# A change to a kernel

A Trainium2 kernel in raw Bass. Each change is traced through the code before it is run; then its result is given, and at the end why.

## The inputs

From the reference program:

~~~python
kernel_name = 'mk_adaln_ffn_d1_seqx_r2_156cc9'
~~~

The reference program's inputs, by name, type and shape:

~~~text
x: float32 [8, 512, 1024]
cond_1: float32 [8, 1]
L0_cond_Wq: float32 [1024, 1024]
L0_cond_Wk: float32 [1024, 1024]
L0_cond_Wv: float32 [1024, 1024]
L0_cond_Wo: float32 [1024, 1024]
L0_ffn_weight: float32 [1024, 1024]
L0_ffn_bias: float32 [1024]
~~~

## The kernel

This version passes the check below. Parts that the changes do not touch are left out, as marked.

~~~python
import concourse.bass as bass
from concourse import mybir
from contextlib import ExitStack
F32 = mybir.dt.float32
F32R = mybir.dt.float32r
BF16 = mybir.dt.bfloat16
ALU = mybir.AluOpType
ACT = mybir.ActivationFunctionType
AX = mybir.AxisListType
P = 128
B, S, D = 8, 512, 1024
DH = 64
KT = D // P
HG = 4
NG = D // DH // HG
EG = HG * DH
# ... lines 17 to 22 left out
MAGIC = 12582912.0
TILES = B * S // P
def due(value):
    return not isinstance(value, int) or value > 0
def apart(eng, passed):
    eng.sem_inc(passed, 1)
def adaln_ffn_kernel(nc, x, xT, cond, wq, wk, wv, wo, wf, bias, out):
# ... lines 30 to 32 left out
    with ExitStack() as ctx:
        def sb(name, shape, dt, scope=ctx):
            return scope.enter_context(nc.sbuf_tensor(name, shape, dt))
        def sem(name):
            return ctx.enter_context(nc.semaphore(name))
# ... lines 38 to 42 left out
        alpha = sb("alpha", [P, 3], F32)
# ... lines 44 to 50 left out
        HALF = D // 2
        CH = KT // 2
# ... lines 53 to 56 left out
        v_tmp = sb("v_tmp", [P, 4, HALF], F32, v_ctx)
        wv_last = sb("wv_last", [P, 3, 2, CH * HALF], F32R, v_ctx)
        xv = sb("xv", [P, 7, 2, CH * P], F32R, v_ctx)
        v_out = sb("v_out", [P, 2, D // DH // 2, 2, DH], F32R, v_ctx)
        v_ctx.close()
        WP = KT * EG
# ... lines 63 to 67 left out
        w_raw_all = sb("w_raw", [P, 2 * WP], F32)
        w_raw = [w_raw_all[:, i * WP:(i + 1) * WP].rearrange("p (k e) -> p k e", e=EG) for i in range(2)]
# ... lines 70 to 98 left out
        proj_ps = [ctx.enter_context(nc.psum_tensor(f"proj_ps{i}", [P, S], F32)) for i in range(2)]
        s_ps = [ctx.enter_context(nc.psum_tensor(f"s_ps{i}", [P, S], F32)) for i in range(2)]
        wf_totals = s_ps[0][:, S - KT:S]
        t_ps = [ctx.enter_context(nc.psum_tensor(f"t_ps{i}", [P, S], F32)) for i in range(2)]
        o_ps = [ctx.enter_context(nc.psum_tensor(f"o_ps{i}", [P, S], F32)) for i in range(2)]
# ... lines 104 to 110 stand in the diff
        x_in = [sem(f"x_in{i}") for i in range(4)]
        x_hi_done = sem("x_hi_done")
        x_lo_done = [sem(f"x_lo_done{i}") for i in range(2)]
# ... lines 114 to 116 left out
        proj_lo_done = sem("proj_lo_done")
# ... lines 118 to 125 left out
        pt_hi_done = sem("pt_hi_done")
        pt_lo_done = sem("pt_lo_done")
        pv_done = sem("pv_done")
# ... lines 129 to 142 stand in the diff
                pe.wait_ge(wqk_lo_done, g * 4 + gi + 1)
            if gi == 0:
                pe.wait_ge(x_lo_done[k % 2], it * (KT // 2) + k // 2 + 1)
            col = slice(n * P, (n + 1) * P)
# ... lines 147 to 149 left out
            for i, (l, r) in enumerate(passes):
                mm = pe.matmul(out, l, r, start=(k == 0 and i == 0), stop=(k == KT - 1 and i == 2))
            if gi == NPROJ - 1:
                mm.then_inc(x_free, 1)
            elif k == KT - 1:
                mm.then_inc(proj_done, 1)
        def proj_ready(eng, it, gi):
            if gi == NPROJ - 1:
                eng.wait_ge(x_free, it * KT + KT)
            else:
                if due(count := it * (NPROJ - 1) + gi + 1):
                    eng.wait_ge(proj_done, count)
        def halves(gi):
            _, blk = groups[gi]
            return [(2 * blk, slice(0, DH), slice(DH, P)), (2 * blk + 1, slice(DH, P), slice(0, DH))]
        def evac_hi(act, it, gi):
            kind, n = groups[gi]
            bank = proj_ps[gi % 2]
            proj_ready(act, it, gi)
            if due(count := (it - 1) * UNITS + (n + 1) * 2 * QT):
                act.wait_ge(s_done, count)
            if kind == "q":
                act.wait_ge(scale_ready, it + 1)
            for head, src, _ in halves(gi):
                if kind == "q":
                    act.activation(q_st[src, head, :], bank[src, :], ACT.Copy,
                                   scale=q_scale[src, 0:1]).then_inc(proj_hi_done, 1)
                else:
                    if head % 2 == 0:
                        if due(count := it * 32):
                            act.wait_ge(k_swapped[n], count)
                    act.activation(k_st[src, head, :], bank[src, :], ACT.Copy).then_inc(proj_hi_done, 1)
        def evac_lo(dve, it, gi):
            kind, n = groups[gi]
            bank = proj_ps[gi % 2]
            for i, (head, src, dst) in enumerate(halves(gi)):
                if due(count := it * NEV + EVAC[gi] - 1 + i):
                    dve.wait_ge(proj_hi_done, count)
                if kind == "q":
                    dve.scalar_tensor_tensor(out=q_st[dst, head, :], in0=bank[src, :], scalar=q_scale[src, 0:1],
                                             in1=q_st[src, head, :].bitcast(F32), op0=ALU.mult,
                                             op1=ALU.subtract).then_inc(proj_lo_done, 1)
                else:
# ... lines 193 to 199 stand in the diff
        def scores(pe, it, u):
            h, qt = divmod(u, QT)
# ... lines 202 to 207 stand in the diff
            q = q_st[:, h, qt * P:(qt + 1) * P]
            pe.matmul(s_ps[u % 2][:, 0:w], q, k_sw[:, h, 0:w], start=True, stop=False)
            pe.matmul(s_ps[u % 2][:, 0:w], q, k_st[:, h, 0:w], start=False, stop=True).then_inc(s_done, 1)
        def mask_max(dve, it, u):
# ... lines 212 to 215 left out
            if due(count := n - 3):
                dve.wait_ge(t_done, count)
            apart(dve, max_may_start)
            dve.tensor_tensor_reduce(prob[:, u % 4, 0:w], s_ps[u % 2][:, 0:w], mask[:, S - w:S], 1.0,
                                     -MASKED, ALU.add, ALU.min, row_min[:, u % 4:u % 4 + 1]).then_inc(max_done, 1)
# ... lines 221 to 230 left out
        def normalise(pool, it, u):
# ... lines 232 to 234 left out
            pool.tensor_tensor(prob[:, u % 4, 0:w], prob[:, u % 4, 0:w],
                               row_inv[:, u % 4:u % 4 + 1].broadcast_to([P, w]), ALU.mult).then_inc(norm_done, 1)
        def transpose(pe, it, u):
# ... lines 238 to 242 left out
            for kb in range(qt + 1):
                mm = pe.transpose(t_ps[u % 2][:, kb * P:(kb + 1) * P], prob[:, u % 4, kb * P:(kb + 1) * P],
                                  ident[:, :])
            mm.then_inc(t_done, 1)
        def pt_view(buf, qt):
            return buf[:, 0:qt + 1, qt * P:(qt + 1) * P]
        def pt_high(act, it, u):
# ... lines 250 to 255 left out
            act.activation(pt_view(pt_hi[h % 2], qt), t_ps[u % 2][:, 0:(qt + 1) * P]
                           .rearrange("p (k q) -> p k q", q=P), ACT.Copy).then_inc(pt_hi_done, 1)
        def pt_low(dve, it, u):
# ... lines 259 to 261 left out
            dve.tensor_tensor(pt_view(pt_lo[h % 2], qt), t_ps[u % 2][:, 0:(qt + 1) * P]
                              .rearrange("p (k q) -> p k q", q=P), pt_view(pt_hi[h % 2], qt).bitcast(F32),
                              ALU.subtract).then_inc(pt_lo_done, 1)
        def times_v(pe, it, h):
# ... lines 266 to 268 left out
            for kb in range(QT):
                q0 = kb * P
                v = v_st[:, kb, h, :]
                for part in (pt_lo, pt_hi):
                    mm = pe.matmul(o_ps[h % 2][:, q0:S], v, part[h % 2][:, kb, q0:S],
                                   start=(kb == 0 and part is pt_lo), stop=(kb == QT - 1 and part is pt_hi))
            mm.then_inc(pv_done, 1)
        def o_lower(act, it, h):
# ... lines 277 to 280 left out
            act.activation(o_low[dst, :], o_ps[h % 2][DH:P, :], ACT.Copy).then_inc(o_low_done, 1)
        def o_add(dve, it, h):
# ... lines 283 to 287 left out
            dve.tensor_tensor(o_sum[h // 2][dst, :], o_ps[h % 2][0:DH, :], o_low[dst, :],
                              ALU.add).then_inc(o_sum_done[h % 2], 1)
        def store_o(sp, it, g, b, blk):
            for parity in range(2):
                sp.wait_ge(o_sum_done[parity], it * NBLK + blk + 2)
            row = g * NBLK + blk
            sp.dma_start(oT[bass.ds(row, 1), :, bass.ds(b, 1), :].rearrange("a p b s -> p (a b s)"), o_sum[blk][:, :]).then_inc(o_out[blk], 16)
        def load_x(sp, it, b):
            for half in x_lo_done:
                if due(count := it * (KT // 2)):
                    sp.wait_ge(half, count)
            for n, arrived in enumerate(x_in):
                ks = slice(n * KT // 4, (n + 1) * KT // 4)
                sp.dma_start(x_raw[:, ks, :], xT[bass.ds(b, 1), :, ks, :].rearrange("a p k s -> p (a k) s"))\
                  .then_inc(arrived, 16)
        def x_high(act, it, k):
            if k % 2 == 0:
                act.wait_ge(x_in[k // 2], (it + 1) * 16)
            if isinstance(it, int) and it == 0:
                act.wait_ge(v_product_done, V_LAST + 3)
            if due(count := (it - 1) * KT + k + 1):
                act.wait_ge(x_free, count)
            act.activation(x_hi[:, k, :], x_raw[:, k, :], ACT.Copy).then_inc(x_hi_done, 1)
        def x_low(eng, it, k):
            if isinstance(it, int) and it == 0:
                eng.wait_ge(v_product_done, V_LAST + 4)
            eng.wait_ge(x_hi_done, it * KT + k + 1)
            eng.tensor_tensor(x_lo[:, k, :], x_raw[:, k, :], x_hi[:, k, :].bitcast(F32),
                              ALU.subtract).then_inc(x_lo_done[k % 2], 1)
        def batch_scale(dve, it, b):
# ... lines 318 to 324 stand in the diff
        def load_v(sp, it, g, b, h):
            if due(count := it * HG - HG + h + 1):
                sp.wait_ge(pv_done, count)
            sp.dma_start(v_st[:, :, h, :].bitcast(F32), v_scr[bass.ds(b, 1), :, :, g, h, :].rearrange("a t p d -> p (a t) d"))\
              .then_inc(v_in[h], 16)
        def load_w(sp, g):
# ... lines 331 to 341 stand in the diff
                eng.tensor_tensor(w_lo[w][:, :, cols], w_raw[w][:, :, cols], w_hi[w][:, :, cols].bitcast(F32),
                                  ALU.subtract).then_inc(wqk_lo_done, 1)
# ... lines 344 to 350 stand in the diff
                    eng.wait_ge(proj_done, it * (NPROJ - 1) + gi + 1)
                eng.activation(w_hi[w][:, :, cols], w_raw[w][:, :, cols], ACT.Copy).then_inc(wqk_hi_done, 1)
        y_ps = [proj_ps, s_ps]
# ... lines 354 to 358 left out
        wf_in = [sem(f"wf_in{i}") for i in range(2)]
        wf_abs_done = sem("wf_abs_done")
        wf_q_done = sem("wf_q_done")
        wf_total = sem("wf_total")
        wf_stored = [sem(f"wf_stored{i}") for i in range(2)]
        wf_q_in = sem("wf_q_in")
        wf_chain = sem("wf_chain")
# ... lines 366 to 388 left out
        def wo_high(act, k):
# ... lines 390 to 394 left out
            act.activation(wo_hi[k], wo_raw[k % 2], ACT.Copy).then_inc(wo_hi_done, 1)
# ... lines 396 to 399 left out
        def load_o(sp, t, p):
# ... lines 401 to 406 left out
            sp.dma_start(o_raw[p].rearrange("p (k s) -> p k s", s=P),
                         oT.rearrange("k p b s -> p k (b s)")[:, :, bass.ds(t * P, P)]).then_inc(o_in[p], 16)
        def o_high(eng, t, p):
            if due(count := (t - p) * 8 + 16):
                eng.wait_ge(o_in[p], count)
            if isinstance(t, int) and t < 2:
                eng.wait_ge(x_free, STEPS * KT)
                eng.activation(o_hi[p], o_raw[p], ACT.Copy).then_inc(o_hi_done, 1)
# ... lines 415 to 419 left out
        def o_low_part(eng, t, p):
            eng.wait_ge(o_hi_done, t + 1)
            eng.tensor_tensor(o_lo[p], o_raw[p], o_hi[p].bitcast(F32), ALU.subtract).then_inc(o_lo_done, 1)
# ... lines 423 to 425 left out
        def attention_out(pe, t, p, half, k):
            first = isinstance(t, int) and t < 2
            if half == 0 and k == 0:
# ... lines 429 to 432 left out
                elif t == 0:
                    pe.wait_ge(proj_lo_done, STEPS * NEV)
# ... lines 435 to 440 left out
            for i, (a, b) in enumerate(((o_lo, wo_hi), (o_hi, wo_lo), (o_hi, wo_hi))):
                mm = pe.matmul(y_ps[p][half][:, :], a[p][:, o], b[k][:, w],
                               start=(k == 0 and i == 0), stop=(k == KT - 1 and i == 2))
            if k == KT - 1:
                mm.then_inc(y_done, 1)
# ... lines 446 to 448 left out
        def quantise(dve, t, p):
# ... lines 450 to 475 left out
            dve.tensor_scalar(y_q[p], y_int[:, :], MAGIC, None, ALU.subtract).then_inc(yq_done, 1)
            dve.tensor_scalar(stats[:, sc:sc + 1], stats[:, sc:sc + 1], alpha[:, 0:1], None, ALU.mult)\
               .then_inc(q_chain, 1)
        def transpose_y(pe, t, p):
# ... lines 480 to 485 left out
            for k in range(KT):
                mm = pe.transpose(yt_ps[:, k * P:(k + 1) * P], y_q[p][:, k * P:(k + 1) * P], identb[:, :])
            mm.then_inc(yt_done, 1)
# ... lines 489 to 494 left out
        def ternary(pe, t, p):
# ... lines 496 to 503 left out
            for half in range(2):
                w = slice(half * HALF, (half + 1) * HALF)
                for k in range(KT):
                    mm = pe.matmul(f_ps[half][:, :], yt_q[:, p, k, :], wf_q[:, k, w],
                                   start=(k == 0), stop=(k == KT - 1))
            mm.then_inc(f_done, 1)
        def load_tile(sp, t, p):
            if isinstance(t, int) and t < 2:
                sp.wait_ge(pv_done, STEPS * HG)
            else:
                if due(count := t - 1):
                    sp.wait_ge(x_bias_done, count)
            sp.dma_start(x_tile[:, p, :], x[bass.ds(t * P, P), :]).then_inc(x_tile_in[p], 16)
        def add_bias(pool, t, p):
            if isinstance(t, int) and t == 0:
                pool.wait_ge(bias_in, 16)
            if due(count := (t - p) * 8 + 16):
                pool.wait_ge(x_tile_in[p], count)
            if due(count := t - 1):
                pool.wait_ge(res_done, count)
            pool.tensor_tensor(x_bias[:, p, :], x_tile[:, p, :], bias_bc[:, :], ALU.add).then_inc(x_bias_done, 1)
        def finish(dve, t, p):
# ... lines 526 to 528 left out
            if due(count := (t - p) * 8 + 1):
                dve.wait_ge(out_done[p], count)
            for half in range(2):
                w = slice(half * HALF, (half + 1) * HALF)
                r = dve.scalar_tensor_tensor(out=res[:, p, w], in0=f_ps[half][:, :],
                                             scalar=stats[:, 3 * p + 2:3 * p + 3], in1=x_bias[:, p, w],
                                             op0=ALU.mult, op1=ALU.add)
            r.then_inc(res_done, 1)
        def store(sp, t, p):
            sp.wait_ge(res_done, t + 1)
            sp.dma_start(out[bass.ds(t * P, P), :], res[:, p, :]).then_inc(out_done[p], 16)
        def pairs(eng, body, end=TILES // 2):
            with eng.Fori(1, end) as i:
# ... lines 542 to 552 stand in the diff
        wv_in = [sem(f"wv_in{i}") for i in range(len(V_PIECES))]
        wv_hi_done = sem("wv_hi_done")
        wv_lo_done = sem("wv_lo_done")
        wv_sum_done = sem("wv_sum_done")
        ws_hi_done = sem("ws_hi_done")
        ws_lo_done = {c: sem(f"ws{c}_lo_done") for c in (S4, S2, S1, S3)}
# ... lines 559 to 564 stand in the diff
        v_ur_done = sem("v_ur_done")
        v_sum_done = sem("v_sum_done")
        v_hi_done = sem("v_hi_done")
        v_lo_done = sem("v_lo_done")
        v_stored = [sem(f"v_stored{i}") for i in range(2)]
        def wv_view(c, part):
            return (wv_first if c < 4 else wv_last)[:, c % 4, part, :].rearrange("p (k e) -> p k e", e=HALF)
        def wv_quad(i, j):
            return wv_raw[:, j * CH:(j + 1) * CH, i * HALF:(i + 1) * HALF]
        def xv_quad(n, i, j):
            return xv_raw[:, n % 2, j, i * CH * P:(i + 1) * CH * P]
        V_TMP_A, V_TMP_U, V_TMP_R, V_TMP_P = range(4)
# ... lines 577 to 589 stand in the diff
                  .then_inc(xv_in[n % 2], 16)
        def load_xv_first(sp, i):
            for j in range(2):
                sp.dma_start(xv_quad(0, i, j).rearrange("p (k s) -> p k s", s=P),
                             xT[0, :, i * CH:(i + 1) * CH, 2 * j * P:(2 * j + 1) * P]).then_inc(xv_first_in[i], 16)
        def load_wv(sp, i):
            for k in range(*V_PIECES[i]):
# ... lines 597 to 603 stand in the diff
        def wv_split(eng, k, low):
            for i, c in enumerate((A11, A21_PLAIN) if k < CH else (A12, A22)):
                raw = wv_raw[:, k, i * HALF:(i + 1) * HALF]
                if low:
                    eng.wait_ge(wv_hi_done, 2 * k + i + 1)
                    eng.tensor_tensor(wv_view(c, 1)[:, k % CH, :], raw, wv_view(c, 0)[:, k % CH, :].bitcast(F32),
                                      ALU.subtract).then_inc(wv_lo_done, 1)
                else:
                    eng.activation(wv_view(c, 0)[:, k % CH, :], raw, ACT.Copy).then_inc(wv_hi_done, 1)
        WV_SUM_PLACE = {S1: (1, 1), S3: (1, 0), S2: (0, 0), S4: (0, 1)}
        WV_SUM_COUNT = {S1: 1, S3: 2, S2: 3, S4: 4}
        WS_HI_COUNT = {S4: 1, S2: 2, S1: 3, S3: 4}
        def wv_sums(dve):
            a11, a12, a21, a22 = wv_quad(0, 0), wv_quad(0, 1), wv_quad(1, 0), wv_quad(1, 1)
            dve.wait_ge(wv_lo_done, 2 * KT)
            dve.tensor_tensor(a22, a21, a22, ALU.add).then_inc(wv_sum_done, 1)
            dve.tensor_tensor(a21, a11, a21, ALU.subtract).then_inc(wv_sum_done, 1)
            dve.wait_ge(wv_sum_done, 2)
            dve.tensor_tensor(a11, a22, a11, ALU.subtract).then_inc(wv_sum_done, 1)
            dve.wait_ge(wv_sum_done, 3)
            dve.tensor_tensor(a12, a12, a11, ALU.subtract).then_inc(wv_sum_done, 1)
# ... lines 625 to 651 stand in the diff
                                  ALU.subtract).then_inc(xv_lo_done, 1)
# ... lines 653 to 670 stand in the diff
            pool.wait_ge(xv_lo_done, base + B22 + 1)
            pool.wait_ge(xv_sum_done, done + 2)
            pool.tensor_tensor(b22, b22, b11, ALU.subtract).then_inc(xv_sum_done, 1)
# ... lines 674 to 709 stand in the diff
                pe.wait_ge(v_copy_done, done + 1)
            elif c == S1:
                bank = bank_z
                pe.wait_ge(v_sum_done, done + 1)
            elif c == S3:
                bank = bank_x[n % 2]
                pe.wait_ge(v_copy_done, done + 2)
            else:
                bank = bank_z
                pe.wait_ge(v_copy_done, done + 3)
            for k in range(CH):
                ks = slice(k * P, (k + 1) * P)
                for m, (xp, wp) in enumerate(((1, 0), (0, 1), (0, 0))):
                    mm = pe.matmul(bank[:, :], xv[:, c, xp, ks], wv_view(c, wp)[:, k, :],
                                   start=(k == 0 and m == 0 and c not in (S2, S3)), stop=(k == CH - 1 and m == 2),
                                   skip_group_check=(c in (S2, S3)))
# ... lines 726 to 764 stand in the diff
        def v_low(dve, n, q):
            dve.wait_ge(v_hi_done, 4 * n + q + 1)
            dve.tensor_tensor(v_out[:, q % 2, :, 1, :], v_source(n, q), v_out[:, q % 2, :, 0, :].bitcast(F32),
# ... lines 768 to 774 stand in the diff
            sp.dma_start(wf_tmp[n % 2], wf[:, n % KT, :]).then_inc(wf_in[n % 2], 16)
        def wf_abs(act, k):
            act.wait_ge(wf_in[k % 2], (k // 2 + 1) * 16)
            act.activation(wf_tmp[k % 2], wf_tmp[k % 2], ACT.Abs, accum_out=wf_sums[:, k:k + 1])\
               .then_inc(wf_abs_done, 1)
        def wf_add_partitions(pe):
            pe.wait_ge(wf_abs_done, KT)
            pe.wait_ge(v_lo_done, 4)
            pe.matmul(wf_totals, ones[:, :], wf_sums[:, :], start=True, stop=True).then_inc(wf_total, 1)
        def wf_scale(dve):
            dve.wait_ge(wf_total, 1)
            dve.tensor_reduce(alpha[:, 2:3], wf_totals, AX.X, ALU.add).then_inc(wf_chain, 1)
            dve.wait_ge(wf_chain, 1)
            dve.tensor_scalar(alpha[:, 0:1], alpha[:, 2:3], 1.0 / (D * D), EPS, ALU.mult, ALU.max)\
               .then_inc(wf_chain, 1)
# ... lines 790 to 805 stand in the diff
        def load_wf_q(sp):
            sp.wait_ge(wqk_lo_done, 4 * NG)
            sp.dma_start(wf_q, wf_scr).then_inc(wf_q_in, 16)
        def v_sp(sp):
# ... lines 810 to 813 left out
                load_wv(sp, i)
            load_xv(sp, 1)
            sp.dma_start(cond_bc[:, :], cond.rearrange("b a -> a b").broadcast_to([P, B])).then_inc(cond_in, 16)
# ... lines 817 to 828 stand in the diff
                    load_wf(sp, 1)
                    load_w(sp, 0)
                if WF_ABS_FROM <= n < WF_ABS_FROM + KT // 2:
                    for k in range(2):
                        load_wf(sp, 2 * (n - WF_ABS_FROM) + 2 + k)
                if WF_FROM <= n < WF_FROM + KT:
                    k = n - WF_FROM
# ... lines 836 to 848 stand in the diff
                v_product(pe, n, S4)
                v_product(pe, n, A12)
                v_product(pe, n, S2)
                v_product(pe, n, S1)
                v_product(pe, n, S3)
                v_product(pe, n, A22)
        def v_act(act):
# ... lines 856 to 883 stand in the diff
                    for gi in range(4):
                        split_w_qk(act, -1, 0, gi, False)
                xv_split(act, n + 1, B22, False)
                xv_split(act, n + 1, B21, False)
                v_high(act, n, 0)
                v_copy(act, n, V_TMP_U)
                if n == PAIRS - 1:
                    for k in range(KT):
                        x_high(act, 0, k)
                xv_split(act, n + 1, T2, False)
                v_copy(act, n, V_TMP_R)
                xv_split(act, n + 1, T1, False)
                xv_split(act, n + 1, T3, False)
                v_high(act, n, 1)
                v_high(act, n, 2)
                v_copy(act, n, V_TMP_P)
                xv_split(act, n + 1, T4, False)
                v_high(act, n, 3)
                if WF_ABS_FROM <= n < WF_ABS_FROM + KT // 2:
                    for k in range(2):
                        wf_abs(act, 2 * (n - WF_ABS_FROM) + k)
# ... lines 905 to 934 stand in the diff
                    split_w_qk(dve, -1, 0, 1, True)
# ... lines 936 to 941 stand in the diff
                    split_w_qk(dve, -1, 0, 3, True)
# ... lines 943 to 948 stand in the diff
                if n == PAIRS - 1:
                    x_low(dve, 0, 4)
                    x_low(dve, 0, 6)
                v_low(dve, n, 1)
                v_low(dve, n, 2)
# ... lines 954 to 966 stand in the diff
                v_ur(pool, n)
            for k in range(3, KT, 2):
# ... lines 969 to 983 left out
        def pe_step(pe, old, now, nxt, qk_for=None, late_for=None, last=False):
            o, n, g = old and old[0], now and now[0], now and now[1]
            def J(gi, *ks):
                if now:
                    for k in ks:
                        project(pe, n, g, gi, k)
            def S(u):
                if u >= 6 and old:
                    scores(pe, o, u)
                elif u < 6 and now:
# ... lines 994 to 1045 left out
            J(2, 2, 3)
            YY(6)
            S(15)
# ... lines 1049 to 1055 stand in the diff
            PV(2)
            J(2, 6)
            S(1)
# ... lines 1059 to 1077 left out
        def act_step(act, old, now, nxt, qk_for=None, late_for=None, last=False):
            o, n, x = old and old[0], now and now[0], nxt and nxt[0]
# ... lines 1080 to 1172 left out
        def dve_step(dve, old, now, nxt, qk_for=None, late_for=None, last=False):
            o, n, x = old and old[0], now and now[0], nxt and nxt[0]
            ending = last and not now
            def M(u):
                if u >= 6 and old:
                    mask_max(dve, o, u)
                elif u < 6 and now:
                    mask_max(dve, n, u)
            def I(u):
                if u >= 5 and old:
                    invert(dve, o, u)
                elif u < 5 and now:
                    invert(dve, n, u)
            def L(u):
                if u >= 2 and old:
                    pt_low(dve, o, u)
                elif u < 2 and now:
# ... lines 1190 to 1196 left out
            def X(*ks):
                if nxt:
                    for k in ks:
# ... lines 1200 to 1202 left out
                    split_w_qk(dve, n, qk_for, gi, True)
            def WO(k):
                if ending:
# ... lines 1206 to 1211 stand in the diff
            if now and old:
                x_low(dve, n, 6)
            WO(2)
# ... lines 1215 to 1258 left out
            OA(2)
            if ending:
                quantise(dve, 0, 0)
# ... lines 1262 to 1269 stand in the diff
            L(15)
            X(0)
            I(2)
# ... lines 1273 to 1287 left out
        def pool_step(pool, old, now, nxt, qk_for=None, late_for=None, last=False):
            o, n, x = old and old[0], now and now[0], nxt and nxt[0]
# ... lines 1290 to 1306 left out
        def sp_step(sp, old, now, nxt, qk_for=None, late_for=None, last=False):
# ... lines 1308 to 1336 left out
            if now and not old:
                for slot in v_stored:
                    sp.wait_ge(slot, PAIRS * 2 * 16)
# ... lines 1340 to 1352 left out
        def _(sp):
# ... lines 1354 to 1366 left out
            for blk in range(NBLK):
                sp.wait_ge(o_out[blk], STEPS * 16 + 1)
# ... lines 1369 to 1413 left out
        def _(pool):
# ... lines 1415 to 1423 left out
            pool.affine_select(out=mask[:, S - P:S], in_=mask[:, S - P:S], compare_op=ALU.is_ge, fill=-MASKED,
                               base=0, pattern=[[-1, P]], channel_multiplier=1).then_inc(fills, 1)
# ... lines 1426 to 1458 left out
~~~

## The check

Each version is built for the chip and then run in the instruction-level simulator with its race detector on. The run must end, and the outputs must be finite and agree with the reference within bounds. A version can fail by a data race, a semaphore race, a deadlock, NaN or inf, wrong values, a read of memory that it has not written, or a refusal by the build. The simulator fills memory that was never written with NaN and refuses most reads of bytes that still belong to an earlier tile.

## Change 1, to the kernel above

~~~diff
--- before.py
+++ after.py
@@ -104,7 +104,7 @@
         const_ready = sem("const_ready")
         cond_in = sem("cond_in")
         scale_ready = sem("scale_ready")
-        w_in = [sem(f"w{n}_in") for n in "qk"]
+        w_in = [sem(f"w{n}_in") for n in "kq"]
         v_in = [sem(f"v_in{h}") for h in range(HG)]
         wqk_hi_done = sem("wqk_hi_done")
         wqk_lo_done = sem("wqk_lo_done")
@@ -129,14 +129,14 @@
         o_low_done = sem("o_low_done")
         o_sum_done = [sem(f"o_sum_done{i}") for i in range(2)]
         o_out = [sem(f"o_out{i}") for i in range(NBLK)]
-        groups = [("q", 0), ("k", 0), ("q", 1), ("k", 1)]
+        groups = [("k", 0), ("q", 0), ("k", 1), ("q", 1)]
         NPROJ = len(groups)
         EVAC = [2, 4, 6, 8]
         NEV = EVAC[-1]
         def project(pe, it, g, gi, k):
             kind, n = groups[gi]
             bank = proj_ps[gi % 2]
-            w = "qkv".index(kind)
+            w = "kq".index(kind)
             if k == 0:
                 if due(count := it * NEV + (EVAC[gi - 2] if gi >= 2 else EVAC[gi + NPROJ - 2] - NEV)):
                     pe.wait_ge(proj_lo_done, count)
@@ -193,7 +193,7 @@
                     dve.tensor_tensor(k_st[dst, head, :], bank[src, :], k_st[src, head, :].bitcast(F32),
                                       ALU.subtract).then_inc(proj_lo_done, 1)
         def swap_k(sp, it, blk):
-            sp.wait_ge(proj_lo_done, it * NEV + EVAC[2 * blk + 1])
+            sp.wait_ge(proj_lo_done, it * NEV + EVAC[2 * blk])
             heads = slice(2 * blk, 2 * blk + 2)
             sp.dma_start(k_sw[0:DH, heads, :].bitcast(F32), k_st[DH:P, heads, :].bitcast(F32)).then_inc(k_swapped[blk], 16)
             sp.dma_start(k_sw[DH:P, heads, :].bitcast(F32), k_st[0:DH, heads, :].bitcast(F32)).then_inc(k_swapped[blk], 16)
@@ -202,6 +202,7 @@
             n = it * UNITS + u
             if u % (2 * QT) == 0:
                 pe.wait_ge(k_swapped[h // 2], (it + 1) * 32)
+                pe.wait_ge(proj_lo_done, it * NEV + EVAC[h // 2 * 2 + 1])
             if due(count := n - 1):
                 pe.wait_ge(max_done, count)
             w = (qt + 1) * P
@@ -318,7 +319,7 @@
             if isinstance(it, int) and it == 0:
                 dve.wait_ge(cond_in, 16)
             else:
-                if due(count := (it - 1) * NEV + EVAC[2]):
+                if due(count := (it - 1) * NEV + EVAC[3]):
                     dve.wait_ge(proj_lo_done, count)
             dve.tensor_scalar(q_scale[:, 0:1], cond_bc[:, bass.ds(b, 1)], 4.0, -float(DH) ** -0.5,
                               ALU.min, ALU.mult).then_inc(scale_ready, 1)
@@ -331,11 +332,11 @@
             if due(count := 4 * g):
                 sp.wait_ge(wqk_lo_done, count)
             for n in range(2):
-                sp.dma_start(w_raw[n][:, :, :], (wq, wk)[n][bass.ds(g, 1), :, :, :]
+                sp.dma_start(w_raw[n][:, :, :], (wk, wq)[n][bass.ds(g, 1), :, :, :]
                              .rearrange("a p k e -> p (a k) e")).then_inc(w_in[n], 16)
         def split_w_qk(eng, it, g, gi, low):
             kind, blk = groups[gi]
-            w = "qkv".index(kind)
+            w = "kq".index(kind)
             cols = slice(blk * P, (blk + 1) * P)
             if low:
                 eng.wait_ge(wqk_hi_done, g * 4 + gi + 1)
@@ -344,7 +345,7 @@
             else:
                 eng.wait_ge(w_in[w], (g + 1) * 16)
                 if isinstance(it, int) and it < 0:
-                    eng.wait_ge(v_product_done, V_LAST + (1 if kind == "q" else 2))
+                    eng.wait_ge(v_product_done, V_LAST + w + 1)
                 elif gi == NPROJ - 1:
                     eng.wait_ge(x_free, it * KT + KT)
                 else:
@@ -542,11 +543,12 @@
                 for p in range(2):
                     body(i * 2 + p, p)
         PAIRS = TILES // 2
-        V_LAST = 7 * (PAIRS - 2)
+        PLAIN = 2
+        V_LAST = 7 * (PAIRS - PLAIN - 1)
         A11, S4, A12, S2, S1, S3, A22 = range(7)
         B11, B22, B21, T2, T1, T3, T4 = range(7)
         A21_PLAIN = S3
-        B_PLAIN = [[T2, T1], [T3, T4]]
+        B_PLAIN = [[[T2, T1], [T3, T4]], [[B11, B21], [B22, T2]]]
         V_PIECES = [(0, 1), (1, 2), (2, 4), (4, 6), (6, 8)]
         xv_in = [sem(f"xv_in{i}") for i in range(2)]
         xv_first_in = [sem(f"xv_first_in{i}") for i in range(2)]
@@ -559,6 +561,7 @@
         xv_hi_done = sem("xv_hi_done")
         xv_lo_done = sem("xv_lo_done")
         xv_sum_done = sem("xv_sum_done")
+        v_half_done = sem("v_half_done")
         v_plain_done = sem("v_plain_done")
         v_product_done = sem("v_product_done")
         v_copy_done = sem("v_copy_done")
@@ -577,13 +580,14 @@
         bank_x, bank_w, bank_z = o_ps, t_ps[0], t_ps[1]
         V_RESULT = [(0, 0, V_TMP_A), (1, 1, V_TMP_R), (1, 0, V_TMP_U), (0, 1, V_TMP_P)]
         V_RESULT_PLAIN = [(0, 0), (0, 1), (1, 0), (1, 1)]
-        def plain_bank(j, i):
-            return (s_ps, proj_ps)[j][i]
+        PLAIN_BANKS = [s_ps + proj_ps, [bank_x[0], bank_w, bank_z, bank_x[1]]]
+        def xv_count(n):
+            return 4 * n if n < PLAIN else 4 * PLAIN + 7 * (n - PLAIN)
+        def v_first(n):
+            return 4 * (n - PLAIN)
         def load_xv(sp, n):
-            if n == 2:
-                sp.wait_ge(xv_lo_done, 4)
-            elif n > 2:
-                sp.wait_ge(xv_lo_done, 4 + 7 * (n - 2))
+            if n >= 2:
+                sp.wait_ge(xv_lo_done, xv_count(n - 1))
             for j in range(2):
                 t = (n % 2 + 2 * j) * P
                 sp.dma_start(xv_raw[:, n % 2, j, :].rearrange("p (k s) -> p k s", s=P), xT[n // 2, :, :, t:t + P])\
@@ -597,7 +601,7 @@
                 sp.dma_start(wv_raw[:, k, :].rearrange("p (g e) -> p g e", e=EG), wv[:, :, k, :].rearrange("g p e -> p g e"))\
                   .then_inc(wv_in[i], 16)
         def store_v(sp, n, q):
-            j, i = V_RESULT_PLAIN[q] if n == 0 else V_RESULT[q][:2]
+            j, i = V_RESULT_PLAIN[q] if n < PLAIN else V_RESULT[q][:2]
             sp.wait_ge(v_lo_done, 4 * n + q + 1)
             sp.dma_start(v_scr[n // 2, n % 2 + 2 * j, :, 2 * i:2 * i + 2, :, :].rearrange("p g h d -> p (g h d)"),
                          v_out[:, q % 2, :, :, :].rearrange("p h a d -> p (h a d)").bitcast(F32)).then_inc(v_stored[q % 2], 16)
@@ -625,27 +629,32 @@
         def ws_high(act, c):
             act.wait_ge(wv_sum_done, WV_SUM_COUNT[c])
             if c == A21_PLAIN:
-                act.wait_ge(v_plain_done, 4)
+                act.wait_ge(v_plain_done, 4 * PLAIN)
             act.activation(wv_view(c, 0), wv_quad(*WV_SUM_PLACE[c]), ACT.Copy).then_inc(ws_hi_done, 1)
         def ws_low(eng, c):
             eng.wait_ge(ws_hi_done, WS_HI_COUNT[c])
             eng.tensor_tensor(wv_view(c, 1), wv_quad(*WV_SUM_PLACE[c]), wv_view(c, 0).bitcast(F32),
                               ALU.subtract).then_inc(ws_lo_done[c], 1)
         XV_PLACE = [(0, 0), (1, 1), (1, 0), (1, 1), (0, 0), (0, 1), (1, 0)]
-        def xv_split_plain(eng, i, j, low):
-            c = B_PLAIN[i][j]
-            n = 2 * i + j
+        def xv_split_plain(eng, p, i, j, low):
+            c = B_PLAIN[p][i][j]
+            n = 4 * p + (2 * i + j if p == 0 else i + 2 * j)
             if low:
                 eng.wait_ge(xv_hi_done, n + 1)
-                eng.tensor_tensor(xv[:, c, 1, :], xv_quad(0, i, j), xv[:, c, 0, :].bitcast(F32),
+                eng.tensor_tensor(xv[:, c, 1, :], xv_quad(p, i, j), xv[:, c, 0, :].bitcast(F32),
                                   ALU.subtract).then_inc(xv_lo_done, 1)
+                return
+            if p == 0:
+                eng.wait_ge(xv_first_in[i], 32)
             else:
-                eng.wait_ge(xv_first_in[i], 32)
-                eng.activation(xv[:, c, 0, :], xv_quad(0, i, j), ACT.Copy).then_inc(xv_hi_done, 1)
+                eng.wait_ge(xv_in[1], 32)
+                if c == T2:
+                    eng.wait_ge(v_half_done, 1)
+            eng.activation(xv[:, c, 0, :], xv_quad(p, i, j), ACT.Copy).then_inc(xv_hi_done, 1)
         def xv_split(eng, n, c, low):
             if n >= PAIRS:
                 return
-            count = 4 + 7 * (n - 1) + c
+            count = xv_count(n) + c
             if low:
                 eng.wait_ge(xv_hi_done, count + 1)
                 eng.tensor_tensor(xv[:, c, 1, :], xv_quad(n, *XV_PLACE[c]), xv[:, c, 0, :].bitcast(F32),
@@ -653,18 +662,22 @@
                 return
             if c == 0:
                 eng.wait_ge(xv_in[n % 2], (n + 1) // 2 * 32)
-            if n > 1:
-                eng.wait_ge(v_product_done, 7 * (n - 2) + c + 1)
-            elif c == T2:
+            if n > PLAIN:
+                eng.wait_ge(v_product_done, 7 * (n - PLAIN - 1) + c + 1)
+            elif c in (B11, B22):
+                eng.wait_ge(v_plain_done, 6)
+            elif c in (B21, T2):
+                eng.wait_ge(v_plain_done, 4 * PLAIN)
+            else:
                 eng.wait_ge(v_plain_done, 4)
             if c >= T2:
-                eng.wait_ge(xv_sum_done, 4 * (n - 1) + {T1: 1, T3: 2, T2: 3, T4: 4}[c])
+                eng.wait_ge(xv_sum_done, v_first(n) + {T1: 1, T3: 2, T2: 3, T4: 4}[c])
             eng.activation(xv[:, c, 0, :], xv_quad(n, *XV_PLACE[c]), ACT.Copy).then_inc(xv_hi_done, 1)
         def xv_sums(pool, n):
             if n >= PAIRS:
                 return
             b11, b12, b21, b22 = xv_quad(n, 0, 0), xv_quad(n, 0, 1), xv_quad(n, 1, 0), xv_quad(n, 1, 1)
-            base, done = 4 + 7 * (n - 1), 4 * (n - 1)
+            base, done = xv_count(n), v_first(n)
             pool.wait_ge(xv_lo_done, base + B11 + 1)
             pool.tensor_tensor(b11, b12, b11, ALU.subtract).then_inc(xv_sum_done, 1)
             pool.tensor_tensor(b12, b22, b12, ALU.subtract).then_inc(xv_sum_done, 1)
@@ -674,36 +687,53 @@
             pool.wait_ge(xv_lo_done, base + B21 + 1)
             pool.wait_ge(xv_sum_done, done + 3)
             pool.tensor_tensor(b21, b21, b22, ALU.subtract).then_inc(xv_sum_done, 1)
+        def v_plain_slice(pe, p, j, i, k):
+            c, a = B_PLAIN[p][k // CH][j], (A11, A21_PLAIN, A12, A22)[2 * (k // CH) + i]
+            ks = slice(k % CH * P, (k % CH + 1) * P)
+            for m, (xp, wp) in enumerate(((1, 0), (0, 1), (0, 0))):
+                mm = pe.matmul(PLAIN_BANKS[p][2 * j + i][:, :], xv[:, c, xp, ks], wv_view(a, wp)[:, k % CH, :],
+                               start=(k == 0 and m == 0), stop=(k == KT - 1 and m == 2))
+            return mm
         def v_plain(pe):
             for k in range(KT):
                 pe.wait_ge(wv_lo_done, 2 * k + 2)
                 if k % CH == 0:
                     pe.wait_ge(xv_lo_done, 2 * (k // CH) + 2)
-                ks = slice(k % CH * P, (k % CH + 1) * P)
                 for j in range(2):
-                    c = B_PLAIN[k // CH][j]
-                    for i, a in enumerate((A11, A21_PLAIN) if k < CH else (A12, A22)):
-                        for m, (xp, wp) in enumerate(((1, 0), (0, 1), (0, 0))):
-                            mm = pe.matmul(plain_bank(j, i)[:, :], xv[:, c, xp, ks], wv_view(a, wp)[:, k % CH, :],
-                                           start=(k == 0 and m == 0), stop=(k == KT - 1 and m == 2))
+                    for i in range(2):
+                        mm = v_plain_slice(pe, 0, j, i, k)
                         if k == KT - 1:
                             mm.then_inc(v_plain_done, 1)
+                if k == CH - 1:
+                    mm.then_inc(v_half_done, 1)
+            for j in range(2):
+                pe.wait_ge(xv_lo_done, 4 + 2 * j + 2)
+                for i in range(2):
+                    for k in range(KT):
+                        mm = v_plain_slice(pe, 1, j, i, k)
+                    mm.then_inc(v_plain_done, 1)
         def v_product(pe, n, c):
-            done = 4 * (n - 1)
-            pe.wait_ge(xv_lo_done, 4 + 7 * (n - 1) + c + 1)
-            if n == 1 and c in ws_lo_done:
+            done = v_first(n)
+            pe.wait_ge(xv_lo_done, xv_count(n) + c + 1)
+            if n == PLAIN and c in ws_lo_done:
                 pe.wait_ge(ws_lo_done[c], 1)
             if c == A11:
                 bank = bank_x[n % 2]
-                if due(count := done - 4):
-                    pe.wait_ge(v_sum_done, count)
+                if n < PLAIN + 2:
+                    pe.wait_ge(v_lo_done, 4 + (1 if n % 2 == 0 else 4))
+                else:
+                    pe.wait_ge(v_sum_done, done - 4)
             elif c == S4:
                 bank = bank_w
-                if due(count := done - 1):
-                    pe.wait_ge(v_sum_done, count)
+                if n == PLAIN:
+                    pe.wait_ge(v_lo_done, 4 + 2)
+                else:
+                    pe.wait_ge(v_sum_done, done - 1)
             elif c == A12:
                 bank = bank_z
-                if due(done):
+                if n == PLAIN:
+                    pe.wait_ge(v_lo_done, 4 + 3)
+                else:
                     pe.wait_ge(v_copy_done, done)
             elif c == S2:
                 bank = bank_x[n % 2]
@@ -726,39 +756,39 @@
             mm.then_inc(v_product_done, 1)
         def v_copy(act, n, which):
             c, bank = [(A11, bank_x[n % 2]), (S2, bank_x[n % 2]), (S1, bank_z), (A22, bank_z)][which]
-            act.wait_ge(v_product_done, 7 * (n - 1) + c + 1)
-            if n > 1:
+            act.wait_ge(v_product_done, 7 * (n - PLAIN) + c + 1)
+            if n > PLAIN:
                 act.wait_ge(v_lo_done, 4 * (n - 1) + {V_TMP_A: 1, V_TMP_R: 2, V_TMP_U: 3, V_TMP_P: 4}[which])
             act.activation(v_tmp[:, which, :], bank[:, :], ACT.Copy).then_inc(v_copy_done, 1)
         def v_sum(dve, n, q):
             place = V_RESULT[q][2]
             if q == 0:
                 bank = bank_z
-                dve.wait_ge(v_product_done, 7 * (n - 1) + A12 + 1)
-                dve.wait_ge(v_copy_done, 4 * (n - 1) + 1)
+                dve.wait_ge(v_product_done, 7 * (n - PLAIN) + A12 + 1)
+                dve.wait_ge(v_copy_done, v_first(n) + 1)
             elif q == 1:
                 bank = bank_x[n % 2]
-                dve.wait_ge(v_product_done, 7 * (n - 1) + S3 + 1)
-                dve.wait_ge(v_ur_done, n)
+                dve.wait_ge(v_product_done, 7 * (n - PLAIN) + S3 + 1)
+                dve.wait_ge(v_ur_done, n - PLAIN + 1)
             elif q == 2:
                 bank = bank_w
-                dve.wait_ge(v_ur_done, n)
+                dve.wait_ge(v_ur_done, n - PLAIN + 1)
             else:
                 bank = bank_x[n % 2]
-                dve.wait_ge(v_copy_done, 4 * n)
+                dve.wait_ge(v_copy_done, v_first(n) + 4)
             dve.tensor_tensor(v_tmp[:, place, :], bank[:, :], v_tmp[:, place, :], ALU.add).then_inc(v_sum_done, 1)
         def v_ur(pool, n):
-            pool.wait_ge(v_copy_done, 4 * (n - 1) + 3)
+            pool.wait_ge(v_copy_done, v_first(n) + 3)
             pool.tensor_tensor(v_tmp[:, V_TMP_U, :], v_tmp[:, V_TMP_U, :], v_tmp[:, V_TMP_R, :], ALU.add)\
                 .then_inc(v_ur_done, 1)
         def v_source(n, q):
-            src = plain_bank(*V_RESULT_PLAIN[q])[:, :] if n == 0 else v_tmp[:, V_RESULT[q][2], :]
+            src = PLAIN_BANKS[n][q][:, :] if n < PLAIN else v_tmp[:, V_RESULT[q][2], :]
             return src.rearrange("p (h d) -> p h d", d=DH)
         def v_high(act, n, q):
-            if n == 0:
-                act.wait_ge(v_plain_done, q + 1)
+            if n < PLAIN:
+                act.wait_ge(v_plain_done, 4 * n + q + 1)
             else:
-                act.wait_ge(v_sum_done, 4 * (n - 1) + q + 1)
+                act.wait_ge(v_sum_done, v_first(n) + q + 1)
             if due(count := (2 * n + q // 2) * 16):
                 act.wait_ge(v_stored[q % 2], count)
             act.activation(v_out[:, q % 2, :, 0, :], v_source(n, q), ACT.Copy).then_inc(v_hi_done, 1)
@@ -768,7 +798,7 @@
                               ALU.subtract).then_inc(v_lo_done, 1)
         wf_tmp = [x_raw_all[:, i * D:(i + 1) * D] for i in range(2)]
         wf_out = [x_raw_all[:, 2 * D + i * D // 2:2 * D + (i + 1) * D // 2].bitcast(BF16) for i in range(2)]
-        WF_ABS_FROM, WF_FROM = 2, 6
+        WF_ABS_FROM, WF_FROM = 3, 7
         def load_wf(sp, n):
             if n >= 2:
                 sp.wait_ge(*((wf_abs_done, n - 1) if n < KT + 2 else (wf_q_done, n - 1 - KT)))
@@ -790,16 +820,21 @@
             dve.wait_ge(wf_chain, 2)
             dve.reciprocal(alpha[:, 1:2], alpha[:, 0:1]).then_inc(wf_chain, 1)
             dve.wait_ge(wf_chain, 3)
-        def wf_ternary(dve, k):
+        def wf_ternary(dve, k, part):
+            if not 0 <= k < KT:
+                return
             raw = wf_tmp[k % 2]
-            dve.wait_ge(wf_in[k % 2], ((KT + k) // 2 + 1) * 16)
-            if k >= 2:
-                dve.wait_ge(wf_stored[k % 2], k // 2 * 16)
-            dve.tensor_scalar(raw, raw, alpha[:, 1:2], MAGIC, ALU.mult, ALU.add).then_inc(wf_chain, 1)
-            dve.wait_ge(wf_chain, 4 + 2 * k)
-            dve.tensor_scalar(raw, raw, MAGIC, 1.0, ALU.subtract, ALU.min).then_inc(wf_chain, 1)
-            dve.wait_ge(wf_chain, 5 + 2 * k)
-            dve.tensor_scalar(wf_out[k % 2], raw, -1.0, None, ALU.max).then_inc(wf_q_done, 1)
+            if part == 0:
+                dve.wait_ge(wf_in[k % 2], ((KT + k) // 2 + 1) * 16)
+                if k >= 2:
+                    dve.wait_ge(wf_stored[k % 2], k // 2 * 16)
+                dve.tensor_scalar(raw, raw, alpha[:, 1:2], MAGIC, ALU.mult, ALU.add).then_inc(wf_chain, 1)
+            elif part == 1:
+                dve.wait_ge(wf_chain, 4 + 2 * k)
+                dve.tensor_scalar(raw, raw, MAGIC, 1.0, ALU.subtract, ALU.min).then_inc(wf_chain, 1)
+            else:
+                dve.wait_ge(wf_chain, 5 + 2 * k)
+                dve.tensor_scalar(wf_out[k % 2], raw, -1.0, None, ALU.max).then_inc(wf_q_done, 1)
         def store_wf(sp, k):
             sp.wait_ge(wf_q_done, k + 1)
             sp.dma_start(wf_scr[:, k, :], wf_out[k % 2]).then_inc(wf_stored[k % 2], 16)
@@ -817,12 +852,19 @@
             load_xv(sp, 2)
             for q in range(4):
                 store_v(sp, 0, q)
-            for n in range(1, PAIRS):
+            load_xv(sp, 3)
+            for q in range(4):
+                store_v(sp, 1, q)
+            for n in range(PLAIN, PAIRS):
                 if n + 2 < PAIRS:
                     load_xv(sp, n + 2)
+                if n == PAIRS - 1:
+                    for slot in wf_stored:
+                        sp.wait_ge(slot, KT // 2 * 16)
+                    load_x(sp, 0, 0)
                 for q in range(4):
                     store_v(sp, n, q)
-                if n == 1:
+                if n == PLAIN:
                     for c in (S4, S2, S1, S3):
                         sp.wait_ge(ws_lo_done[c], 1)
                     load_wf(sp, 0)
@@ -836,13 +878,9 @@
                     store_wf(sp, k)
                     if k + 2 < KT:
                         load_wf(sp, KT + k + 2)
-                if n == WF_FROM + KT:
-                    for slot in wf_stored:
-                        sp.wait_ge(slot, KT // 2 * 16)
-                    load_x(sp, 0, 0)
         def v_pe(pe):
             v_plain(pe)
-            for n in range(1, PAIRS):
+            for n in range(PLAIN, PAIRS):
                 v_product(pe, n, A11)
                 if n == WF_FROM:
                     wf_add_partitions(pe)
@@ -856,28 +894,36 @@
             load_wv(act, 0)
             for i, (k0, k1) in enumerate(V_PIECES):
                 if i == 0:
-                    xv_split_plain(act, 0, 0, False)
-                    xv_split_plain(act, 0, 1, False)
+                    xv_split_plain(act, 0, 0, 0, False)
+                    xv_split_plain(act, 0, 0, 1, False)
                 if i == 2:
-                    xv_split_plain(act, 1, 0, False)
-                    xv_split_plain(act, 1, 1, False)
+                    xv_split_plain(act, 0, 1, 0, False)
+                    xv_split_plain(act, 0, 1, 1, False)
                 act.wait_ge(wv_in[i], 16 * (k1 - k0))
                 for k in range(k0, k1):
                     wv_split(act, k, False)
-            xv_split(act, 1, B11, False)
-            xv_split(act, 1, B22, False)
-            xv_split(act, 1, B21, False)
+            xv_split_plain(act, 1, 0, 0, False)
+            xv_split_plain(act, 1, 1, 0, False)
+            xv_split_plain(act, 1, 0, 1, False)
+            xv_split_plain(act, 1, 1, 1, False)
+            for q in range(4):
+                v_high(act, 0, q)
             ws_high(act, S4)
             ws_high(act, S2)
             ws_high(act, S1)
-            xv_split(act, 1, T2, False)
-            xv_split(act, 1, T1, False)
+            xv_split(act, 2, B11, False)
+            xv_split(act, 2, B22, False)
+            for q in range(2):
+                v_high(act, 1, q)
+            xv_split(act, 2, B21, False)
+            xv_split(act, 2, T2, False)
+            v_high(act, 1, 2)
+            xv_split(act, 2, T1, False)
             ws_high(act, S3)
-            xv_split(act, 1, T3, False)
-            xv_split(act, 1, T4, False)
-            for q in range(4):
-                v_high(act, 0, q)
-            for n in range(1, PAIRS):
+            v_high(act, 1, 3)
+            xv_split(act, 2, T3, False)
+            xv_split(act, 2, T4, False)
+            for n in range(PLAIN, PAIRS):
                 v_copy(act, n, V_TMP_A)
                 xv_split(act, n + 1, B11, False)
                 if n == PAIRS - 1:
@@ -905,30 +951,41 @@
         def v_dve(dve):
             for i, (k0, k1) in enumerate(V_PIECES):
                 if i == 0:
-                    xv_split_plain(dve, 0, 0, True)
-                    xv_split_plain(dve, 0, 1, True)
+                    xv_split_plain(dve, 0, 0, 0, True)
+                    xv_split_plain(dve, 0, 0, 1, True)
                 if i == 2:
-                    xv_split_plain(dve, 1, 0, True)
-                    xv_split_plain(dve, 1, 1, True)
+                    xv_split_plain(dve, 0, 1, 0, True)
+                    xv_split_plain(dve, 0, 1, 1, True)
                 for k in range(k0, k1):
                     wv_split(dve, k, True)
-            xv_split(dve, 1, B11, True)
-            xv_split(dve, 1, B22, True)
-            xv_split(dve, 1, B21, True)
+            xv_split_plain(dve, 1, 0, 0, True)
+            xv_split_plain(dve, 1, 1, 0, True)
+            xv_split_plain(dve, 1, 0, 1, True)
+            xv_split_plain(dve, 1, 1, 1, True)
             wv_sums(dve)
+            for q in range(4):
+                v_low(dve, 0, q)
             ws_low(dve, S4)
             ws_low(dve, S2)
-            xv_split(dve, 1, T2, True)
             ws_low(dve, S1)
-            xv_split(dve, 1, T1, True)
+            xv_split(dve, 2, B11, True)
+            xv_split(dve, 2, B22, True)
+            for q in range(2):
+                v_low(dve, 1, q)
+            xv_split(dve, 2, B21, True)
+            xv_split(dve, 2, T2, True)
+            v_low(dve, 1, 2)
+            xv_split(dve, 2, T1, True)
             ws_low(dve, S3)
-            xv_split(dve, 1, T3, True)
-            xv_split(dve, 1, T4, True)
-            for q in range(4):
-                v_low(dve, 0, q)
-            for n in range(1, PAIRS):
+            v_low(dve, 1, 3)
+            xv_split(dve, 2, T3, True)
+            xv_split(dve, 2, T4, True)
+            for n in range(PLAIN, PAIRS):
                 xv_split(dve, n + 1, B11, True)
                 xv_split(dve, n + 1, B22, True)
+                if n == WF_FROM:
+                    wf_scale(dve)
+                wf_ternary(dve, n - WF_FROM, 0)
                 if n == PAIRS - 1:
                     batch_scale(dve, 0, 0)
                     split_w_qk(dve, -1, 0, 0, True)
@@ -936,6 +993,7 @@
                 v_sum(dve, n, 0)
                 xv_split(dve, n + 1, B21, True)
                 v_low(dve, n, 0)
+                wf_ternary(dve, n - WF_FROM, 1)
                 xv_split(dve, n + 1, T2, True)
                 if n == PAIRS - 1:
                     split_w_qk(dve, -1, 0, 2, True)
@@ -943,6 +1001,7 @@
                     x_low(dve, 0, 0)
                     x_low(dve, 0, 2)
                 xv_split(dve, n + 1, T1, True)
+                wf_ternary(dve, n - WF_FROM, 2)
                 v_sum(dve, n, 1)
                 v_sum(dve, n, 2)
                 xv_split(dve, n + 1, T3, True)
@@ -954,13 +1013,9 @@
                 v_sum(dve, n, 3)
                 xv_split(dve, n + 1, T4, True)
                 v_low(dve, n, 3)
-                if n == WF_FROM:
-                    wf_scale(dve)
-                if WF_FROM <= n < WF_FROM + KT:
-                    wf_ternary(dve, n - WF_FROM)
         def v_pool(pool):
-            xv_sums(pool, 1)
-            for n in range(1, PAIRS):
+            xv_sums(pool, PLAIN)
+            for n in range(PLAIN, PAIRS):
                 xv_sums(pool, n + 1)
                 if n == PAIRS - 1:
                     x_low(pool, 0, 1)
@@ -1049,7 +1104,7 @@
             T(12)
             J(2, 4, 5)
             if not old:
-                pe.wait_ge(v_sum_done, 4 * (PAIRS - 1))
+                pe.wait_ge(v_sum_done, 4 * (PAIRS - PLAIN))
             S(0)
             T(13)
             YY(7)
@@ -1206,6 +1261,8 @@
                     wo_low(dve, k)
             if old:
                 evac_lo(dve, o, 3)
+                if now:
+                    batch_scale(dve, n, now[2])
             L(2)
             I(5)
             M(6)
@@ -1262,8 +1319,6 @@
             M(1)
             L(14)
             V(2)
-            if nxt:
-                batch_scale(dve, *nxt)
             I(1)
             M(2)
             W(1)
~~~

### Trace

1. Hunks in order.
- `w_in` names, `groups`, `"kq".index`: K is now gi 0 and 2, Q is gi 1 and 3.
- `swap_k` waits for `EVAC[2 * blk]`; `scores` gains a `proj_lo_done` wait.
- `batch_scale` waits for `EVAC[3]` and moves from the prior step to just after `evac_lo(dve, o, 3)`.
- `load_w` and `split_w_qk` follow the kq order.
- `PLAIN = 2`: pairs 0 and 1 are computed plainly, pair 1 into o_ps/t_ps from xv slots B11, B22, B21, T2. `v_half_done` is new. Pair counters such as those of `v_product_done` and `v_sum_done` are rebased.
- WF stages start one pair later, and `wf_ternary` splits into three parts. `load_x` moves to the head of n=15. The `v_*` orders change, and the PE tail wait becomes `4 * (PAIRS - PLAIN)`.

2. Weights. `load_w` fills w_raw[0] from wk and w_raw[1] from wq. `split_w_qk` and `project` both use `"kq".index(kind)`, so gi 0,2 read w=0 and gi 1,3 read w=1. The first-split wait is `V_LAST + w + 1`: 1 for buffer 0 and 2 for buffer 1, the same per buffer as before. Later splits of gi wait for the projection of the same gi. The mapping is consistent.

3. K path. Are both K halves written before the swap? gi=0 gives `proj_lo_done` = 8it+2, and swap blk 0 waits for 8it+`EVAC[0]`=8it+2. Block 1 waits for 8it+6, which is gi=2. k_sw is overwritten only after `evac_hi` waited for `s_done` (it-1)*16+8 or +16, so the old scores are complete. k_st is overwritten only after `k_swapped[n]` reaches it*32, both DMAs in full.

4. Q path. K swapped no longer implies that Q is written. `scores` now waits at u=0 for 8it+`EVAC[1]`=8it+4 and at u=8 (h=2) for 8it+`EVAC[3]`=8it+8. Those are Q groups 1 and 3, which closes that read.

5. q_scale. It is overwritten for n after `evac_lo(dve, o, 3)`. That evacuation waited for `proj_hi_done` up to 8o+8, so the last ACT reader is finished; the DVE readers are covered by the wait (n-1)*8+8, with n-1=o. The first Q reader of n is `evac_hi` gi=1, waiting for `scale_ready` n+1. Can ACT block DVE from reaching it? DVE needs only group 3 of the old step, whose scale was made one step earlier. The first step has no `old`, and `v_dve` calls `batch_scale(dve, 0, 0)` there. The tuple layout behind `now[2]` is set in lines left out; the printed lines show only now[0]=it and now[1]=g, so b in position 2 is plausible but unseen. ACT step order is also left out.

6. Plain pair counts. Pair 0 splits use indices 2i+j in call order: 0..3. Pair 1 uses 4+i+2j with calls (0,0),(1,0),(0,1),(1,1): 4,5,6,7. PE for j=0 waits for 6 and reads B11 and B22, indices 4 and 5. For j=1 it waits for 8 and reads B21 and T2. These match.

7. Slot T2 is reused within the plain phase: pair 0 holds (i=0,j=0) in T2 and pair 1 writes (1,1) there. Pair 0's T2 is read for k=0..3 only. `v_half_done` is raised by the last matmul at k=3, and the Trainium skill's tensor engine page says that matmuls complete in program order. ACT waits for 1; the DVE low half follows `xv_hi_done`. PE reaches k=3 on splits that ACT and DVE issued earlier, so no cycle arises.

8. Pair 2 splits. B11 and B22 wait for `v_plain_done` 6 (both j=0 groups of pair 1). B21 and T2 wait for 8. T1, T3 and T4 were used only by pair 0 and wait for 4. `xv_in[0]` needs 32, and `load_xv(2)` supplies two times 16. Raw slot 0 is reloaded after `xv_lo_done` 4, slot 1 for pair 3 after 8, and pair 4 after 15. Those are exactly the ends of pairs 0, 1 and 2. T sums: T1 needs 1, T3 2, T2 3, T4 4, from `v_first(2)=0`, in the order Pool issues them.

9. PSUM banks. Pair 1 uses q0 o_ps[0], q1 t_ps[0], q2 t_ps[1], q3 o_ps[1].
- Pair 2 A11 into o_ps[0] waits for `v_lo_done` 5, S4 into t_ps[0] for 6, A12 into t_ps[1] for 7.
- Pair 3 A11 into o_ps[1] waits for 8.
- Pair 4 A11 waits for `v_sum_done` 8-4=4, all of pair 2.
- `v_low` follows `v_high` through `v_hi_done`, so each count covers both readers.

Pair 0 uses s_ps and proj_ps, in the `2*j+i` order that `v_source` also uses. The wf total in s_ps[0] waits for `v_lo_done` 4. No bank is shared by an unfinished reader.

10. Weight slots. S4, S2 and S1 (1, 3, 4) are not among plain slots 0, 5, 2, 6. S3 is slot 5, and `ws_high` waits for `v_plain_done` 8 before replacing it. `wv_sums` alters raw weights only after `wv_lo_done` 16. The products of pair 2 wait for each `ws_lo_done[c]`.

11. Startup deadlock? `v_high(0,2)` needs `v_stored[0]` at 16: SP has passed `load_xv(2)` (xv_lo 4) and stores (0,0) after `v_low(0,0)`, which DVE issues after wv_sums and needs only ACT's `v_high(0,0)`. `load_xv(3)` needs 8, which DVE reached before `v_low(0,0)`. `v_high(1,2)` needs 48: store (1,0), after `v_low(1,0)`, which precedes B21 on DVE. ACT and DVE list B11, B22, v(1,0), v(1,1), B21, T2, v(1,2), T1, S3, v(1,3), T3, T4 in the same order. It drains.

12. Steady state. Pair 8 B11 waits for 7*(8-3)+1=36; pair 7 A11 is product 7*5+1=36. `v_ur_done` at n=2 is 1 and at n=15 is 14. `V_LAST`=91=7*13, the products before pair 15. The tail wait is 4*14=56 against 14 pairs of four sums. `v_stored` per parity is 16*2*16=512, unchanged by plain or fast pairs.

13. WF. Abs runs at n=3..6, giving 8. At n=7 PE totals after A11, needing nothing later from DVE, so `wf_scale` after B22 finishes: ACT's B22 split needs S4 of pair 7, which follows the totals. Chain: scale gives 3, k=0 gives 4, 5; k=1 gives 6, 7; k=7 gives 18, 19. Waits 4+2k and 5+2k fit. Load 8 is issued at SP n=6, and load 10 after `wf_q_done` 1 at n=7, used at n=9. `wf_stored` for k=2 needs 16 from n=7. At n=15 k=8 returns at once. The last part runs at n=14.

14. `load_x` at the head of n=15 follows all stores of 14, then both `wf_stored` at 64, the same place on the queue as the end of n=14. ACT reads after `x_in`. `load_w` at n=2 still follows all `ws_lo_done`. Aliased addresses of w_raw and x_raw are in lines left out, but no release moved earlier relative to the products or splits it names.

15. Weighing. No printed wait came out short, and no cycle was found. The riskiest new access is the T2 rewrite for pair 1, closed by `eng.wait_ge(v_half_done, 1)`; next is reuse of o_ps/t_ps, closed by the `v_lo_done` 5 to 8 waits. The remainder of doubt lies in `now[2]` and the unseen step order. The forecast is a pass.

Verdict before the run: it passes the check (chance of passing: 86 in 100).

### Result

The version passed the check.

## Why change 1 passed

A near version deadlocked:

~~~text
DeadlockException: Deadlock detected!
simulate(): machine quiescent with 21 timeline(s) still parked — deadlock:
  core 0 I-12765: parked on SemWait { wait: SyncWait { sync_type: semaphore, id: 128, ant_name: Some("inv_done"), wait_mode: sem_ge_imm, wait_value: Some(1), wait_reg: None }, receive_overhead_ns: 35 }
  core 0 I-2720: parked on SemWait { wait: SyncWait { sync_type: semaphore, id: 195, ant_name: Some("v_sum_done"), wait_mode: sem_ge_imm, wait_value: Some(60), wait_reg: None }, receive_overhead_ns: 12 }
[cut]
~~~

From that version to this one:

~~~diff
--- before.py
+++ after.py
@@ -1105,5 +1105,5 @@
             J(2, 4, 5)
             if not old:
-                pe.wait_ge(v_sum_done, 4 * (PAIRS - 1))
+                pe.wait_ge(v_sum_done, 4 * (PAIRS - PLAIN))
             S(0)
             T(13)
~~~

The easiest place to break is a total kept outside the V phase. `v_sum` is the only printed place that raises `v_sum_done`, by 1 a call. TILES is 8 * 512 / 128 = 32, so PAIRS is 16. In `v_dve` the loop is now `for n in range(PLAIN, PAIRS)`, pairs 2 to 15, with q = 0 to 3 in each: 14 * 4 = 56 increments. Pairs 0 and 1 finish through `v_high` and `v_low` straight from PSUM and raise nothing there.

The first attention step waits before its first `S(0)`. With `4 * (PAIRS - PLAIN)` it asks for 56, which the last `v_sum` supplies. The near version kept `4 * (PAIRS - 1)`, which is 60, and its message shows an instruction parked on `v_sum_done` with `wait_value: Some(60)`. No schedule can produce the missing four, so PE stops before its first scores. The instruction parked on `inv_done` for 1 is likely a consequence: no scores, no row statistics.

In the kernel before the change only pair 0 was plain. Fifteen pairs gave 60, so the same expression was exact there. The rule, that a wait must not exceed the increments the program makes, comes from the code's counts and is confirmed by the message. A chip run of either version: not run.

The trace in hindsight. The forecast was right. Step 12 decided it: "the tail wait is 4*14=56 against 14 pairs of four sums" is exactly the line in which the near version differs. The recount agrees elsewhere too: `v_lo_done` 5, 6, 7 and 8 for the reused banks, raw-slot reloads at `xv_lo_done` 4, 8 and 15, and `wf_chain` reaching 19 for k = 7. Step 5 took the meaning of `now[2]` as plausible, and its ACT order was in left-out lines; step 14 left the aliasing of `w_raw` and `x_raw` open. The pass settles these for this check: the batch index gave right values and no race was reported.

To carry over. When a change moves one more iteration from a counted path to another, recount every absolute wait on that path's semaphores, including the ones in later phases, against the increments still made.
